# A change to a kernel

A Trainium2 kernel in raw Bass. Each change is traced through the code before it is run; then its result is given, and at the end why.

## The inputs

From the reference program:

~~~python
kernel_name = 'mk_adj_preln_d4_adj_r2_2b8be6'
~~~

The reference program's inputs, by name, type and shape:

~~~text
x: float32 [4096, 128]
adj: float32 [4096, 4096]
L0_gnn_gat_W: float32 [3, 128, 128]
L0_gnn_gat_a: float32 [3, 256, 1]
L0_gnn_edge_Wih: float32 [384, 128]
L0_gnn_edge_Whh: float32 [384, 128]
L0_gnn_edge_bih: float32 [384]
L0_gnn_edge_bhh: float32 [384]
L0_gnn_node_Wih: float32 [384, 128]
L0_gnn_node_Whh: float32 [384, 128]
L0_gnn_node_bih: float32 [384]
L0_gnn_node_bhh: float32 [384]
L1_gnn_weight: float32 [128, 128]
L1_gnn_bias: float32 [128]
L2_gnn_W: float32 [128, 128]
L2_gnn_attn_src: float32 [1, 128]
L2_gnn_attn_dst: float32 [1, 128]
L3_gnn_evals: float32 [4096]
L3_gnn_t: float32 [1]
~~~

## The kernel

This version passes the check below. Parts that the changes do not touch are left out, as marked.

~~~python
from contextlib import ExitStack, nullcontext
import concourse.bass as bass
from concourse import mybir
F32 = mybir.dt.float32
BF16 = mybir.dt.bfloat16
I32 = mybir.dt.int32
ALU = mybir.AluOpType
ACT = mybir.ActivationFunctionType
AX = mybir.AxisListType
P = 128
N = 4096
C = 128
T = N // P
CH = 512
Q = N // CH
B = CH // P
G = T // B
SLOT = B * CH
HALF = N // 2
HEADS = 3
N_LOADS = 18
STEPS = 2 * T
HRING = 5
FAR = 3e38
BIG = 1e30
FAR_UNIT = 2.0 ** 64
STEEP = 2.0 ** 126
NEAR_UNIT = 2.0 ** -64
TINY = 1e-15
MAXNORM = 1.0 - 1e-5
CLIP = 1.0 - 2.0 ** -23
SLOPE = 0.2
LINKS_3, LINKS_5 = 54, 13
NEG0 = 32
VC = 1 + 3 * 2 * HEADS
class Chain:
    def __init__(self, engine, sem):
        self.engine, self.sem, self.at, self.n = engine, sem, 0, 0
    def __call__(self, instruction):
        self.n += 1
        instruction.then_inc(self.sem, 1)
        self.engine.wait_ge(self.sem, self.at + self.n)
    def also(self, instruction):
        self.n += 1
        instruction.then_inc(self.sem, 1)
    def enter(self, i, per):
        self.kept, self.per = self.at + self.n, per
        self.at, self.n = i * per + self.kept, 0
    def leave(self, times):
        assert self.n == self.per, (self.n, self.per)
        self.at, self.n = self.kept + times * self.per, 0
class Count:
    def __init__(self):
        self.at, self.n = 0, 0
    def __call__(self):
        self.n += 1
        return self.at + self.n
    def enter(self, i, per):
        self.kept, self.per = self.at + self.n, per
        self.at, self.n = i * per + self.kept, 0
    def leave(self, times):
        assert self.n == self.per, (self.n, self.per)
        self.at, self.n = self.kept + times * self.per, 0
def s_flat(s, i):
    return s[:, 3 * i:3 * i + 3, :].rearrange("p a t -> p (a t)")
def build(nc, x, adj, adjT, diag, gatW, gatWT, gata, wih, whh, bih, bhh, w1, bias1, w2, att_s, att_d,
          evals, t_in, ident_in, notI_in, sel_in, out):
    PASS_EDGES, PASS_MAX, PASS_HYP, PASS_GATMAX, PASS_SPEC, PASS_BACK = range(6)
    used = [8 * p + 8 * (p > PASS_MAX) for p in range(6)]
    ctx = ExitStack()
    with ctx:
        def sb(name, shape, dt=F32):
            return ctx.enter_context(nc.sbuf_tensor(name, shape, dt))
        def sem(name):
            return ctx.enter_context(nc.semaphore(name))
        banks = [ctx.enter_context(nc.psum_tensor(f"bank{i}", [P, CH], F32)) for i in range(8)]
# ... lines 77 to 92 left out
        groups = [r.rearrange("p (b i) -> p b i", b=B) for r in ring]
        X = at(64, T, C)
        R = 80
        H = at(R, T, C)
        HT = at(R + 16, N)
        mask_pos = [at(R + 32 + 4 * i, B, CH, dt=BF16) for i in range(2)]
        mask_neg = [at(R + 40 + 4 * i, B, CH, dt=BF16) for i in range(2)]
        edge_rows = at(R + 66, 2 * P)[0:HEADS * T, :]
        sums = at(R + 72, N)
        gwT = at(R + 88, HEADS * C)
        V, VR = at(R + 90, T, 2 * HEADS), at(R + 91, T, 2 * HEADS)
        V19 = at(R + 92, T, VC, dt=BF16)
        gw = at(R + 104, HEADS * C)
        NM, DEN = at(R + 105.5, 2, T * HEADS), at(R + 106.25, 2, T * HEADS)
# ... lines 107 to 125 left out
        TMP = at(R + 48, T, C)
        ACC = at(R + 64, T, C)
# ... lines 128 to 139 left out
        not_i = sb("not_i", [P, P], BF16)
# ... lines 141 to 144 left out
        U = sb("U", [P, 2 * HEADS])
# ... lines 146 to 165 left out
        sup_d = nc.dram_tensor("sup_d", (P, CH + N), F32, kind="Internal").ap()
        hT_d = nc.dram_tensor("hT_d", (P, N), F32, kind="Internal").ap()
        e_d = nc.dram_tensor("e_d", (2 * HEADS, N), F32, kind="Internal").ap()
        nm_d = nc.dram_tensor("nm_d", (HEADS * T, P), F32, kind="Internal").ap()
        mask_d = nc.dram_tensor("mask_d", (STEPS, P, HALF), BF16, kind="Internal").ap()
        gat_d = nc.dram_tensor("gat_d", (3 * T, P), F32, kind="Internal").ap()
# ... lines 172 to 185 left out
        S = {n: sem(n) for n in names}
        loaded = [sem(f"tile_loaded{i}") for i in range(G)]
# ... lines 188 to 192 left out
        freed = [sem(f"tile_freed{i}") for i in range(G)]
# ... lines 194 to 197 left out
        def diagonal_blocks(slot):
            step = CH + P
            return arena[:, slot * SLOT:slot * SLOT + B * step].rearrange("p (b k) -> p b k", k=step)[:, :, 0:P]
        def settle(engine, name):
            engine.sem_inc(S[name], 1)
        block = ctx.enter_context(nc.Block())
        @block.sync
        def _(sp):
            def load(p, i, g, src):
                sp.wait_ge(freed[g], i + (used[p] + 1))
                sp.dma_start(groups[g], src).then_inc(loaded[g], 16)
# ... lines 209 to 214 left out
            for p in range(6):
                if p == PASS_MAX:
                    v = adjT.rearrange("(t p) i -> p t i", p=P)
                    for half in range(2):
                        with sp.Fori(0, 4) as i:
                            for g in range(G):
                                n = used[p] + half * 8 + g // 4 + 1
                                for slot, dst, src in (
                                        (g % 4, ring[g % 4], natural[:, bass.ds(i * G + g, 1), half * HALF:(half + 1) * HALF]
                                         .rearrange("p r j -> p (r j)")),
                                        (4 + g % 4, groups[4 + g % 4], v[:, B * g:B * g + B, bass.ds(i * CH + half * 4 * CH, CH)])):
                                    sp.wait_ge(freed[slot], i * 2 + n)
                                    sp.dma_start(dst, src).then_inc(loaded[slot], 16)
                    for n in range(STEPS):
                        half, t, slot = n // T, n % T, n % HRING
                        if n < HRING:
                            sp.wait_ge(freed[slot], used[PASS_HYP] + 1)
                        else:
                            sp.wait_ge(S["heads_ready"], HEADS * (n - HRING + 1))
# ... lines 234 to 236 left out
                elif p == PASS_GATMAX:
                    sp.wait_ge(S["even_mask_stored"], 16 * (STEPS // 2))
                    sp.wait_ge(S["odd_mask_stored"], 16 * (STEPS // 2))
                    for n in range(STEPS):
                        sp.wait_ge(freed[n % G], n // G + used[p] + 1)
                        sp.dma_start(not_positive[n % G], mask_d[n]).then_inc(loaded[n % G], 16)
                    for n in range(STEPS):
                        half, t, slot = n // T, n % T, n % G
                        if n < G:
                            sp.wait_ge(freed[slot], used[PASS_SPEC] + 1)
                        else:
                            sp.wait_ge(S["gat_w_ready"], n - G + 1)
                        sp.dma_start(ring[slot], adjT[t * P:(t + 1) * P, half * HALF:(half + 1) * HALF])\
                            .then_inc(gat_loaded[slot], 16)
                elif p in (PASS_SPEC, PASS_BACK):
                    for n in range(STEPS):
# ... lines 253 to 255 left out
                        else:
                            sp.wait_ge(freed[slot], used[p] + n // G + 1)
                        sp.dma_start(ring[slot], streams[p][t * P:(t + 1) * P, half * HALF:(half + 1) * HALF])\
                            .then_inc(loaded[slot], 16)
                else:
                    v = streams[p].rearrange("(t p) i -> p t i", p=P)
# ... lines 262 to 265 left out
        def _(pool):
# ... lines 267 to 276 left out
            for dst, src in loads:
                pool.dma_start(dst, src).then_inc(S["const_loaded"], 16)
            pool.wait_ge(S["turn_copied"], G)
            pool.dma_start(hT_d, HT).then_inc(S["hT_stored"], 16)
            pool.wait_ge(S["edge_rows_ready"], 1)
            for part in range(2):
# ... lines 283 to 287 left out
            def broadcast(first_row, half, place, signal):
                for h in range(HEADS):
                    pool.dma_start(e_bc[:, place * HEADS + h, :],
                                   e_d[first_row + h, half * HALF:(half + 1) * HALF].partition_broadcast(P))\
                        .then_inc(S[signal], 16)
# ... lines 293 to 297 left out
            for half in range(2):
# ... lines 299 to 303 left out
                for q in range(B * half, B * half + B):
                    for g in range(G):
                        if g == q:
                            pool.wait_ge(loaded[4 + q % 4], 16 * (used[PASS_MAX] + 2 * q + q // 4 + 1))
                            d = diagonal_blocks(4 + q % 4)
                            pool.tensor_tensor(d, d, not_i[:].unsqueeze(1).broadcast_to([P, B, P]), ALU.mult)\
# ... lines 310 to 327 left out
            for half in range(2):
                for h in range(HEADS):
                    if half == 0 and h == HEADS - 1:
                        pool.wait_ge(S["hw_turned"], G)
                    if half == 1:
                        pool.wait_ge(freed[5 + h], used[PASS_HYP] + 1)
                    pool.dma_start(nm_bc[half][h], nm_v[h, half * HALF:(half + 1) * HALF].partition_broadcast(P))\
                        .then_inc(nm_loaded[half], 16)
# ... lines 336 to 338 left out
            for i in range(Q // 2):
                pool.dma_start(HT[:, pieces[i]], hT_d[:, pieces[i]]).then_inc(cells_loaded[i], 16)
            pool.wait_ge(S["probs_free"], HEADS * STEPS + 4)
            pool.wait_ge(S["support_stored"], 16 * Q)
# ... lines 343 to 369 left out
        def _(pe):
            pe.wait_ge(S["first_loaded"], 64)
            pe.wait_ge(S["ones_ready"], 1)
            turned = [0]
            def turn(l):
                for k in range(G):
                    pe.wait_ge(S["h_ready"], G * l + k + 1)
                    if turned[0] >= 2:
                        pe.wait_ge(S["turn_copied"], turned[0] - 1)
                    for b in range(B):
                        last = pe.transpose(banks[turned[0] % 2][:, b * P:(b + 1) * P], H[:, B * k + b, :], ident[:])
                    last.then_inc(S["tiles_turned"], 1)
                    turned[0] += 1
                    yield k
            def project(k, w):
                pe.wait_ge(S["turn_copied"], G + k + 1)
                if k >= 2:
                    pe.wait_ge(S["mx_copied"], k - 1)
                for b in range(B):
                    t = B * k + b
                    last = pe.matmul(banks[2 + k % 2][:, b * P:(b + 1) * P], HT[:, t * P:(t + 1) * P], w,
                                     start=True, stop=True)
                last.then_inc(S["mx_done"], 1)
            def turn_chunk(q, u):
                pe.wait_ge(S["chunk_evacuated"], q + (8 * u + 1))
                for b in range(B):
                    last = pe.transpose(banks[1][:, b * P:(b + 1) * P], chunk[:, b * P:(b + 1) * P], ident[:])
                last.then_inc(S["chunk_turned"], 1)
            for h in range(HEADS):
                last = pe.matmul(banks[4][:, 2 * h:2 * h + 2], gwT[:, h * C:(h + 1) * C], ga[:, 2 * h:2 * h + 2],
                                 start=True, stop=True)
            last.then_inc(S["u_ready"], 1)
            pe.wait_ge(S["u_ready"], 2)
            def edge_values(k):
                pe.wait_ge(S["turn_copied"], k + 1)
                for t in range(B * k, B * k + B):
                    last = pe.matmul(banks[5][:, 6 * t:6 * t + 6], HT[:, t * P:(t + 1) * P], U[:], start=True, stop=True)
                last.then_inc(S["v_ready"], 1)
            for k in turn(0):
                if k:
                    edge_values(k - 1)
            edge_values(G - 1)
            pe.wait_ge(S["v19_ready"], 1)
            pe.wait_ge(S["const_loaded"], 16 * N_LOADS)
            def edge_columns(q):
                pe.wait_ge(S["sums_copied"], 2 * q + 2)
                for t in range(B * q, B * q + B):
                    last = pe.matmul(banks[6][:, 8 * t:8 * t + 7], sums[:, t * P:(t + 1) * P], sel[:, 0:7], start=True, stop=True)
                last.then_inc(S["edge_cols_summed"], 1)
            for q in range(Q):
                plus, minus = banks[(3, 0)[q % 2]], banks[(4, 1)[q % 2]]
                for g in range(G):
                    pe.wait_ge(S["masks_ready"], q * (2 * G) + 2 * (g + 1))
                    for b in range(B):
                        t = B * g + b
                        first, end = t == 0, t == T - 1
                        pe.matmul(plus[0:VC, :], V19[:, t, :], mask_pos[g % 2][:, b, :], start=first, stop=end)
                        last = pe.matmul(minus[NEG0:NEG0 + VC, :], V19[:, t, :], mask_neg[g % 2][:, b, :],
                                         start=first, stop=end)
                    last.then_inc(freed[g], 1)
                    if g == 2 and q:
                        edge_columns(q - 1)
            edge_columns(Q - 1)
            for part in range(2):
                pe.wait_ge(S["edge_values_scaled"], part + 1)
                last = pe.transpose(banks[7][0:HEADS * T, part * P:(part + 1) * P], nmf[:, part, :], ident[:])
            last.then_inc(S["edge_rows_turned"], 1)
            pe.sem_inc(S["support_copied"], 1)
            for q in range(Q):
                pe.wait_ge(S["support_copied"], q + 1)
                for g in range(G):
                    pe.wait_ge(loaded[4 + g % 4], 16 * (used[PASS_MAX] + 2 * q + g // 4 + 1))
                    if g == q:
                        pe.wait_ge(S["diagonal_ready"], q + 1)
                    for b in range(B):
                        t = B * g + b
                        last = pe.matmul(banks[2][:], H[:, t, :], groups[4 + g % 4][:, b, :], start=(t == 0), stop=(t == T - 1))
                    last.then_inc(freed[4 + g % 4], 1)
            pe.wait_ge(S["den_ready"], 2)
            pe.transpose(banks[0][0:HEADS * T, 0:P], nmf[:, 2, :], ident[:]).then_inc(S["nm_turned"], 1)
            pe.wait_ge(S["support_copied"], Q + 1)
            def turn_group(k):
                if k >= 2:
                    pe.wait_ge(S["hw_turn_copied"], k - 1)
                for b in range(B):
                    last = pe.transpose(banks[3 + k % 2][:, b * P:(b + 1) * P], H[:, B * k + b, :], ident[:])
                last.then_inc(S["hw_turned"], 1)
            turn_group(0)
            turn_group(1)
            for k in range(G):
                pe.wait_ge(S["hw_turn_copied"], k + 1)
                for t in range(B * k, B * k + B):
                    if t >= 2:
                        pe.wait_ge(S["hw_copied"], t - 1)
                    pe.matmul(banks[1 + t % 2][:, 0:HEADS * C], hT_pair[k % 2][:, (t - B * k) * P:(t - B * k + 1) * P], gw,
                              start=True, stop=True).then_inc(S["hw_ready"], 1)
                if k + 2 < G:
                    turn_group(k + 2)
# ... lines 468 to 475 left out
            def gates(q, cell):
# ... lines 477 to 489 left out
                pe.matmul(bank[2][:], wx[cell][:, 2 * C:], xin, start=True, stop=True)
                pe.matmul(bank[3][:], wh[cell][:, 2 * C:], HT[:, chunk_q], start=True, stop=True).then_inc(S["gates_done"], 1)
            def turn_gru(q):
                pe.wait_ge(S["gru_out"], min(2 * q + 3, 2 * Q))
                for b in range(B):
                    last = pe.transpose(banks[3][:, b * P:(b + 1) * P], so[q % 2][:, b * P:(b + 1) * P], ident[:])
                last.then_inc(S["gru_turned"], 1)
# ... lines 497 to 508 left out
            def turn_normalised(q):
                pe.wait_ge(S["h_ready"], q + (2 * G + 1))
                for b in range(B):
                    last = pe.transpose(banks[5][:, b * P:(b + 1) * P], h4[:, b, :], ident[:])
                last.then_inc(S["tiles_turned"], 1)
            def project_chunk(q):
                pe.wait_ge(S["turn_copied"], q + (2 * G + 1))
                for b in range(B):
                    last = pe.matmul(banks[6][:, b * P:(b + 1) * P], hT4[:, b * P:(b + 1) * P], w2s[:], start=True, stop=True)
                last.then_inc(S["mx_done"], 1)
            def hyperbolic(q, first):
                if not first:
                    pe.wait_ge(S["chunk_evacuated"], q)
                for g in range(G):
# ... lines 523 to 526 left out
                    elif g == 7:
                        project_chunk(q - 1)
                    pe.wait_ge(loaded[g], q * 16 + 16 * (used[PASS_HYP] + 1))
                    for b in range(B):
                        last = pe.matmul(banks[0][:], M1[:, B * g + b, :], groups[g][:, b, :],
                                         start=(g == 0 and b == 0), stop=(g == G - 1 and b == B - 1))
                    last.then_inc(freed[g], 1)
                turn_chunk(q, 0)
            hyperbolic(0, True)
# ... lines 536 to 546 left out
            def turn_quarter(half, b):
                q = B * half + b
                pe.wait_ge(S["chunk_evacuated"], 8 + q + 1)
                if q >= 2:
                    pe.wait_ge(S["chunk_stored"], Q + q - 1)
                for k in range(B):
                    last = pe.transpose(banks[2 + b % 2][:, k * P:(k + 1) * P], out_c[:, b * CH + k * P:b * CH + (k + 1) * P], ident[:])
                last.then_inc(S["chunk_turned"], 1)
            def turn_denominators(half):
                pe.wait_ge(S["den_out"], half + 1)
                if half:
                    pe.wait_ge(S["acc_used"], half)
                for k in range(B):
                    last = pe.transpose(banks[4][:, k * P:(k + 1) * P], den_c[:, k * P:(k + 1) * P], ident[:])
                last.then_inc(S["den_turned"], 1)
# ... lines 562 to 582 left out
            def turn_result(u, half, b):
                q, bank = B * half + b, banks[B * half + b % 2]
                pe.wait_ge(S["chunk_evacuated"], 8 * u + q + 1)
                if b >= 2 and u == 2:
                    pe.wait_ge(S["chunk_stored"], u * Q + q - 1)
                elif b >= 2:
                    pe.wait_ge(S["ready_to_store"], q - 1)
                for k in range(B):
                    last = pe.transpose(bank[:, k * P:(k + 1) * P], out_c[:, b * CH + k * P:b * CH + (k + 1) * P], ident[:])
                last.then_inc(S["chunk_turned"], 1)
            def stream(p, u, stationary):
                for n in range(STEPS):
# ... lines 595 to 601 left out
                    if t == 0 and (u, half) == (3, 1):
                        pe.wait_ge(S["chunk_stored"], 3 * Q)
                    pe.wait_ge(loaded[slot], 16 * (used[p] + n // G + 1))
                    for b in range(B):
                        last = pe.matmul(banks[B * half + b][:], stationary[:, t, :], ring[slot][:, b * CH:(b + 1) * CH],
                                         start=(t == 0), stop=(t == T - 1))
                    last.then_inc(freed[slot], 1)
                    if 3 <= t < 3 + B:
                        if half:
                            turn_result(u, 0, t - 3)
                        elif u == 3:
                            turn_result(2, 1, t - 3)
            stream(PASS_SPEC, 2, H)
            stream(PASS_BACK, 3, M1)
            for b in range(B):
                turn_result(3, 1, b)
        @block.scalar
        def _(act):
            def root(l, q):
                act.wait_ge(S["ln_var"], q + (G * l + 1))
                act.activation(ln[:, 1, :], ln[:, 0, :], ACT.Sqrt).then_inc(S["ln_sd"], 1)
            def turn_copy(l, k):
                act.wait_ge(S["tiles_turned"], G * l + k + 1)
                act.activation(HT[:, k * CH:(k + 1) * CH], banks[(G * l + k) % 2][:], ACT.Copy)\
                    .then_inc(S["turn_copied"], 1)
            def evacuate(q, p, u):
                act.wait_ge(freed[G - 1], q + (used[p] + 2))
                act.activation(chunk, banks[0][:], ACT.Copy).then_inc(S["chunk_evacuated"], 1)
                act.wait_ge(S["chunk_turned"], q + (8 * u + 1))
            for q in range(Q):
                root(0, q)
                if q == 0:
                    act.wait_ge(S["u_ready"], 1)
                    act.activation(U[:], banks[4][:, 0:6], ACT.Copy).then_inc(S["u_ready"], 1)
                else:
                    turn_copy(0, q - 1)
            turn_copy(0, Q - 1)
            act.wait_ge(S["v_ready"], G)
            act.activation(V.rearrange("p t v -> p (t v)"), banks[5][:, 0:6 * T], ACT.Copy).then_inc(S["v_copied"], 1)
            act.wait_ge(S["sums_cleared"], 1)
            for q in range(Q):
                cols = slice(q * CH, (q + 1) * CH)
                act.wait_ge(freed[G - 1], q + 2)
                act.activation(sums[0:VC, cols], banks[(3, 0)[q % 2]][0:VC, :], ACT.Copy).then_inc(S["sums_copied"], 1)
                act.activation(sums[NEG0:NEG0 + VC, cols], banks[(4, 1)[q % 2]][NEG0:NEG0 + VC, :], ACT.Copy,
                               accum_out=negatives[NEG0:NEG0 + VC, q:q + 1]).then_inc(S["sums_copied"], 1)
            act.wait_ge(S["edge_rows_turned"], 1)
            act.activation(edge_rows, banks[7][0:HEADS * T, 0:2 * P], ACT.Copy).then_inc(S["edge_rows_ready"], 1)
            roots, tanhs, logs = Count(), Count(), Count()
            def row_root(s_, a, b_):
                act.wait_ge(S["norms_ready"], roots())
                act.activation(s_[:, b_, :], s_[:, a, :], ACT.Sqrt).then_inc(S["norms_rooted"], 1)
            def row_tanh(s_, a, b_):
                act.wait_ge(S["tanh_in"], tanhs())
                act.activation(s_[:, b_, :], s_[:, a, :], ACT.Tanh).then_inc(S["tanh_out"], 1)
            def row_log(s_):
                act.wait_ge(S["log_in"], logs())
                act.activation(s_[:, 11, :], s_[:, 11, :], ACT.Ln).then_inc(S["log_out"], 1)
            row_root(s, 13, 13)
            row_tanh(s, 14, 14)
            for part in range(4):
                with act.Fori(0, 2) as i:
                    for g in range(G):
                        if g % 2 == 0:
                            slot = (g + 1) % 4
                            act.wait_ge(loaded[slot], i * 32 + 16 * (used[PASS_MAX] + 4 * part + (g + 1) // 4 + 1))
                            if part in (0, 3):
                                act.wait_ge(S["blocks_cleared"], i * G + (2 * G * (part // 3) + g + 2))
# ... lines 670 to 682 left out
                        if g in (1, 6):
                            with act.If(i) if part == 0 else nullcontext():
                                if g == 1:
                                    act.wait_ge(freed[G - 1], i * 2 + (used[PASS_MAX] + 4 * part + 1))
                                    act.activation(sup_c, banks[2][:], ACT.Copy).then_inc(S["support_copied"], 1)
                                else:
                                    act.wait_ge(S["support_stored"], i * 16 + 2 * part * 16)
                                    settle(act, "act_settled")
            act.wait_ge(freed[G - 1], used[PASS_HYP] + 1)
            act.activation(sup_c, banks[2][:], ACT.Copy).then_inc(S["support_copied"], 1)
            act.wait_ge(S["row_max_final"], 1)
            act.activation(s_flat(s, 0), s_flat(s, 0), ACT.Exp).then_inc(S["den_scaled"], 1)
# ... lines 695 to 699 left out
            act.wait_ge(S["nm_turned"], 1)
            act.activation(rows[:], banks[0][0:HEADS * T, 0:P], ACT.Copy).then_inc(S["nm_rows_ready"], 1)
            for t in range(T):
                act.wait_ge(S["hw_ready"], t + 1)
                act.activation(hW[:, t, :], banks[1 + t % 2][:, 0:HEADS * C], ACT.Copy).then_inc(S["hw_copied"], 1)
            act.wait_ge(S["flag_ready"], 1)
            signed = act.value_load(flag_i[NEG0:NEG0 + 1, 0:1], min_val=0, max_val=1)
            def copy_heads(half):
                act.wait_ge(S["probs_free"], HEADS * T * (half + 1) + 4)
                for b in range(B):
                    last = act.activation(attT[half][:, b * CH:(b + 1) * CH], banks[B * half + b][:], ACT.Copy, scale=1.0 / HEADS)
                last.then_inc(S["att_copied"], 1)
# ... lines 712 to 729 left out
            def scale_chunk(q):
                act.wait_ge(S["gru_turned"], q + 1)
                if q:
                    act.wait_ge(S["x_added"], q)
                for b in range(B):
                    last = act.activation(x_add[:, b * C:(b + 1) * C], banks[3][:, b * C:(b + 1) * C], ACT.Copy,
                                          scale=dg[:, B * q + b:B * q + b + 1])
                last.then_inc(S["gru_scaled"], 1)
            def relu_chunk(q):
                act.wait_ge(S["ln_factors"], q + 1)
                for b in range(B):
                    t = B * q + b
                    last = act.activation(H[:, t, :], X[:, t, :], ACT.Relu, bias=ln[:, 2, b:b + 1], scale=ln[:, 1, b:b + 1])
                last.then_inc(S["h_ready"], 1)
                act.wait_ge(S["h_ready"], G + q + 1)
            squared = Count()
            def row_squares(i, rows_of, q):
                n = squared()
                if n > 1:
                    act.wait_ge(S["squares_ready"], n - 1)
                for b in range(B):
                    t = B * q + b
                    last = act.activation(junk[:, b, :], rows_of[:, t, :], ACT.Square, accum_out=s[:, i, t:t + 1])
                last.then_inc(S["squares_ready"], 1)
# ... lines 754 to 778 left out
            def project_copy(k):
                act.wait_ge(S["mx_done"], k + 1)
                act.activation(M1[:, B * k:B * k + B, :].rearrange("p b c -> p (b c)"), banks[2 + k % 2][:], ACT.Copy)\
                    .then_inc(S["mx_copied"], 1)
                act.wait_ge(S["mx_copied"], k + 1)
                row_squares(5, M1, k)
# ... lines 785 to 795 left out
            with act.Fori(0, Q) as q:
                for c, per in ((roots, 2), (tanhs, 2), (logs, 1)):
                    c.enter(q, per)
                evacuate(q, PASS_HYP, 0)
                act.activation(acc4.rearrange("p b c -> p (b c)"), banks[1][:], ACT.Copy).then_inc(S["chunk_stored"], 1)
                row_root(s4, 3, 4)
                row_root(s4, 5, 6)
# ... lines 803 to 806 left out
                act.wait_ge(S["tiles_turned"], q + (2 * G + 1))
                act.activation(hT4, banks[5][:], ACT.Copy).then_inc(S["turn_copied"], 1)
                act.wait_ge(S["mx_done"], q + (G + 1))
                act.activation(M2[:, bass.ds(q * B, B), :].rearrange("p b c -> p (b c)"), banks[6][:], ACT.Copy)\
# ... lines 811 to 813 left out
            act.wait_ge(S["gat_cols_turned"], 2)
            act.activation(rows[0:T, :], banks[2][0:T, 0:P], ACT.Copy).then_inc(S["gat_rows_ready"], 1)
            act.wait_ge(S["gat_cols_turned"], 3)
            act.wait_ge(S["gat_rows_stored"], 16)
            act.activation(rows[0:2 * T, :], banks[2][0:2 * T, 0:P], ACT.Copy).then_inc(S["gat_rows_ready"], 1)
            act.wait_ge(S["first_dst_loaded"], 32)
            def slopes(n):
                half, t = n // T, n % T
                if n >= 4:
                    act.wait_ge(S["gat_w_free"], n - 3)
                if n == T:
                    act.wait_ge(S["dst_loaded"], 32)
                act.activation(gat_p[n % 4], dst_all[1][:, half * HALF:(half + 1) * HALF], ACT.Identity, scale=1.0,
                               bias=s[:, 8, t:t + 1]).then_inc(S["gat_slope_ready"], 1)
            def copy_out(half):
                act.wait_ge(S["gat_w_free"], T * (half + 1))
                if half:
                    act.wait_ge(S["chunk_turned"], Q + B)
                for b in range(B):
                    act.activation(out_c[:, b * CH:(b + 1) * CH], banks[((0, 1, 2, 3), (5, 6, 7, 0))[half][b]][:], ACT.Copy)\
                        .then_inc(S["chunk_evacuated"], 1)
            def copy_denominators(half):
                if half:
                    act.wait_ge(S["den_turned"], half)
                else:
                    act.wait_ge(S["den_cleared"], 1)
                for b in range(B):
                    last = act.activation(den_c[32 * b:32 * b + 1, :], banks[(4, 1)[half]][32 * b:32 * b + 1, :], ACT.Copy)
                last.then_inc(S["den_out"], 1)
            def store_quarter(q):
                act.wait_ge(S["chunk_turned"], q + (8 + 1))
                act.activation(ACC[:, q * B:q * B + B, :].rearrange("p b c -> p (b c)"), banks[2 + q % 2][:], ACT.Copy)\
                    .then_inc(S["chunk_stored"], 1)
            def store_denominators(half):
                act.wait_ge(S["den_turned"], half + 1)
                act.activation(s[:, 6, T // 2 * half:T // 2 * (half + 1)].rearrange("p (b k) -> p b k", b=B),
                               banks[4][:].rearrange("p (k b z) -> p b k z", k=B, b=B)[:, :, :, 0], ACT.Copy).then_inc(S["acc_used"], 1)
            slopes(0)
            slopes(1)
# ... lines 853 to 887 left out
            def copy_result(p, u, half):
                act.wait_ge(freed[G - 1], used[p] + B * (half + 1) + 1)
                act.wait_ge(S["chunk_turned"], 8 * u + B * half)
                for b in range(B):
                    act.activation(out_c[:, b * CH:(b + 1) * CH], banks[B * half + b][:], ACT.Copy)\
                        .then_inc(S["chunk_evacuated"], 1)
            def scale_result(half):
                for q in range(B * half, B * half + B):
                    act.wait_ge(S["chunk_turned"], 8 * 2 + q + 1)
                    for k in range(B):
                        last = act.activation(M1[:, B * q + k, :], banks[B * half + q % 2][:, k * C:(k + 1) * C], ACT.Copy,
                                              scale=s[:, 7, B * q + k:B * q + k + 1])
                    last.then_inc(S["chunk_stored"], 1)
# ... lines 901 to 906 left out
        def _(dve):
# ... lines 908 to 910 left out
            def sc(i):
                return s[:, i, :]
            def ts(o, a, s1, s2, op0, op1=ALU.bypass):
                ch(v.tensor_scalar(o, a, s1, s2, op0, op1) if s2 is not None else v.tensor_scalar(o, a, s1, None, op0))
            def tt(o, a, b_, op):
                ch(v.tensor_tensor(o, a, b_, op))
            def x_tile(q, b):
                return X[:, bass.ds(q * B + b, 1), :].rearrange("p b c -> p (b c)")
            def variances(l, q):
                settle(dve, "dve_settled")
                for b in range(B):
                    (ch if b == B - 1 else ch.also)(v.bn_stats(bn[:, b, :], x_tile(q, b)))
                settle(dve, "dve_settled")
                for b in range(B):
                    (ch if b == B - 1 else ch.also)(v.bn_aggr(mv[:, b, :], bn[:, b, :]))
                v.tensor_scalar(ln[:, 0, :], mv[:, :, 1], 1e-5, None, ALU.add).then_inc(S["ln_var"], 1)
            def factors(l, q, last=True):
                r, nb = ln[:, 1, :], ln[:, 2, :]
                dve.wait_ge(S["ln_sd"], q + (G * l + 1))
                if last:
                    dve.wait_ge(S["h_ready"], q + G * l)
                ch(v.reciprocal(r, r))
                tt(ln[:, 3, :], r, r, ALU.mult)
                ch(v.scalar_tensor_tensor(ln[:, 3, :], ln[:, 3, :], -0.5, ln[:, 0, :], ALU.mult, ALU.mult))
                ch(v.scalar_tensor_tensor(r, ln[:, 3, :], 1.5, r, ALU.add, ALU.mult))
                final = v.scalar_tensor_tensor(nb, mv[:, :, 0], -1.0, r, ALU.mult, ALU.mult)
                if last:
                    final.then_inc(S["ln_factors"], 1)
                    dve.wait_ge(S["ln_factors"], q + (1 if l == 1 else Q + 1))
                else:
                    ch(final)
            def normalise(l, q, h_of):
                r, nb = ln[:, 1, :], ln[:, 2, :]
                factors(l, q, last=False)
                for b in range(B):
                    (ch if b == B - 1 else ch.also)(v.tensor_scalar(h_of[:, b, :], x_tile(q, b), r[:, b:b + 1], nb[:, b:b + 1],
                                                                    ALU.mult, ALU.add))
                v.tensor_scalar(h_of, h_of, 0.0, None, ALU.max).then_inc(S["h_ready"], 1)
                dve.wait_ge(S["h_ready"], q + (G * l + 1))
            for q in range(Q):
                if q % 2 == 0:
                    dve.wait_ge(x_loaded[q // 2], 16)
                variances(0, q)
                normalise(0, q, H[:, B * q:B * q + B, :])
            ch(v.memset(V19, 1.0))
            v.memset(sums, 0.0).then_inc(S["sums_cleared"], 1)
            dve.wait_ge(S["v_copied"], 1)
            for part in range(3):
                src = V if part == 0 else VR
                dst = V19[:, :, 1 + 6 * part:7 + 6 * part]
                if part < 2:
                    ch(v.tensor_copy(dst, src))
                    tt(VR, src, dst, ALU.subtract)
                else:
                    v.tensor_copy(dst, src).then_inc(S["v19_ready"], 1)
            dve.wait_ge(S["first_loaded"], 64)
            for q in range(Q):
                for g in range(G):
                    dve.wait_ge(loaded[g], q * 16 + 16)
                    if q == g:
                        d = diagonal_blocks(g)
                        ch(v.tensor_tensor(d, d, not_i[:].unsqueeze(1).broadcast_to([P, B, P]), ALU.mult))
                    if g >= 2:
                        dve.wait_ge(freed[g - 2], q + 2)
                    else:
                        dve.wait_ge(freed[g + 6], q + 1)
                    v.tensor_scalar(mask_pos[g % 2], groups[g], 0.0, None, ALU.is_gt).then_inc(S["masks_ready"], 1)
                    v.tensor_scalar(mask_neg[g % 2], groups[g], 0.0, None, ALU.is_lt)\
                        .then_inc(S["masks_ready"], 1)
            dve.wait_ge(S["const_loaded"], 16 * N_LOADS)
            dve.wait_ge(freed[G - 1], Q + 1)
            dve.wait_ge(S["edge_cols_summed"], Q)
            linear = banks[6][:, 0:8 * T].rearrange("p (t k) -> p t k", k=8)[:, :, 0:7]
            ch(v.tensor_copy(ecol[:, :, 0:7], linear))
            ch(v.scalar_tensor_tensor(ecol[:, :, 0:7], ecol[:, :, 0:7], SLOPE, linear, ALU.mult, ALU.max))
            edge_values = nmf[:].rearrange("p a (h t) -> p a t h", h=HEADS)
            v.tensor_scalar(edge_values[:, 0], ecol[:, :, 0:HEADS], -NEAR_UNIT, None, ALU.mult).then_inc(S["edge_values_scaled"], 1)
            tt(ecol[:, :, 4:7], ecol[:, :, 4:7], ecol[:, :, 0:HEADS], ALU.subtract)
            v.tensor_scalar(edge_values[:, 1], ecol[:, :, 4:7], -NEAR_UNIT, None, ALU.mult).then_inc(S["edge_values_scaled"], 1)
            at_count = slice(NEG0, NEG0 + 1)
            dve.wait_ge(S["sums_copied"], 2 * Q)
            ch(v.tensor_reduce(flag[at_count, :], negatives[at_count, :], AX.X, ALU.max))
            ts(flag[at_count, :], flag[at_count, :], 1.0, None, ALU.min)
            v.tensor_copy(flag_i[at_count, :], flag[at_count, :]).then_inc(S["flag_ready"], 1)
            dve.wait_ge(S["flag_ready"], 1)
            any_negative = dve.value_load(flag_i[NEG0:NEG0 + 1, 0:1], min_val=0, max_val=1)
            roots, tanhs, logs = Count(), Count(), Count()
            def rooted(ins):
                ins.then_inc(S["norms_ready"], 1)
                dve.wait_ge(S["norms_rooted"], roots())
            def tanhed(ins):
                ins.then_inc(S["tanh_in"], 1)
                dve.wait_ge(S["tanh_out"], tanhs())
# ... lines 1004 to 1021 left out
            def over(s_, o, a, b_):
                ch(v.reciprocal(s_[:, 12, :], s_[:, b_, :]))
                tt(s_[:, o, :], s_[:, a, :], s_[:, 12, :], ALU.mult)
# ... lines 1025 to 1038 left out
            def maxima_part(part, link, signed):
# ... lines 1040 to 1043 left out
                elif part % 2 == 0:
                    dve.wait_ge(S["second_broadcast" if half else "e_broadcast"], 16 * HEADS)
                with dve.Fori(0, 2) as i:
                    link.enter(i, (G // 2 + G + 2 * G * HEADS if signed else G // 2) + 1)
                    for g in range(G):
                        half_rows = ring[g % 4]
                        for k in (g, g + 1) if g % 2 == 0 else ():
                            dve.wait_ge(loaded[k % 4], i * 32 + 16 * (used[PASS_MAX] + 4 * part + k // 4 + 1))
                            if on_diagonal:
                                settle(dve, "dve_settled")
                                d = ring_all[:, bass.ds(i * (G * P) + (k % 4 * SLOT + k * P), P)]
                                v.tensor_tensor(d, d, not_i[:], ALU.mult).then_inc(S["blocks_cleared"], 1)
                        if on_diagonal:
                            dve.wait_ge(S["blocks_cleared"], i * G + (2 * G * half + g + 1))
# ... lines 1058 to 1104 left out
            v.tensor_tensor(f1.rearrange("p (h t) -> p h t", h=HEADS), by_head[:, 0], NM[:, 1, :].rearrange(rt, h=HEADS),
                            ALU.subtract).then_inc(S["row_max_final"], 1)
            dve.wait_ge(S["den_scaled"], 2)
            tt(f0.rearrange("p (h t) -> p h t", h=HEADS), f0.rearrange("p (h t) -> p h t", h=HEADS),
# ... lines 1109 to 1112 left out
            dve.wait_ge(S["den_scaled"], 3)
            v.tensor_tensor(nmf[:, 2, :], nmf[:, 0, :], nmf[:, 1, :], ALU.subtract).then_inc(S["den_ready"], 1)
            dve.wait_ge(S["logits_used"], 2 * T * HEADS + 3)
            for k in range(G):
# ... lines 1117 to 1123 left out
            def begin_tile(n, link):
                half, t, tile = n // T, n % T, ring[n % HRING]
                dve.wait_ge(heads_loaded[n % HRING], 16 * (n // HRING + 1))
                if t == 0:
                    dve.wait_ge(nm_loaded[half], 16 * HEADS)
                if t // (T // 2) == half:
                    d = tile[:, t % (T // 2) * P:(t % (T // 2) + 1) * P]
                    link(v.tensor_tensor(d, d, not_i[:], ALU.mult))
# ... lines 1132 to 1148 left out
            def heads_pass(link, signed):
                if not signed:
                    v.sem_inc(S["last_exponents_ready"], STEPS)
                for k in range(2):
                    exponents(k, link, signed)
                for k in range(HEADS * STEPS):
                    dve.wait_ge(S["probs_ready"], k + 1)
                    v.tensor_tensor(probs[k % 4], probs[k % 4], ring[k // HEADS % HRING], ALU.mult)\
                        .then_inc(S["heads_ready"], 1)
                    if k + 2 < HEADS * STEPS:
                        exponents(k + 2, link, signed)
# ... lines 1160 to 1193 left out
            def squares(o, a, tmp):
                tt(tmp, a, a, ALU.mult)
                rooted(v.tensor_reduce(o, tmp, AX.X, ALU.add))
# ... lines 1197 to 1238 left out
                def factor(i):
                    return sc(i)[:, tiles].unsqueeze(2).broadcast_to([P, B, C])
# ... lines 1241 to 1244 left out
            def c4(i):
                return s4[:, i, :]
            def wide4(col):
                return col.unsqueeze(2).broadcast_to([P, B, C])
# ... lines 1249 to 1312 left out
            def scores(n):
                half, t, buf = n // T, n % T, gat_p[n % 4]
                if n == T:
                    dve.wait_ge(S["dst_loaded"], 32)
                dve.wait_ge(S["gat_slope_ready"], n + 1)
                v.scalar_tensor_tensor(buf, dst_all[0][:, half * HALF:(half + 1) * HALF], s[:, 0, t:t + 1], buf,
                                       ALU.add, ALU.max).then_inc(S["gat_logit_ready"], 1)
# ... lines 1320 to 1355 left out
def kernel(**inputs):
# ... lines 1357 to 1361 left out
    def cols(a, n):
        return np.ascontiguousarray(a.reshape(n, P).T)
    def row(a):
        return np.ascontiguousarray(np.broadcast_to(a.reshape(1, C), (P, C)))
    not_i = np.ones((P, 15 * P), ml_dtypes.bfloat16)
# ... lines 1367 to 1369 left out
    for part in range(3):
# ... lines 1371 to 1391 left out
    aps = [nc.dram_tensor(f"in_{k}", a.shape, mybir.dt.from_np(a.dtype), kind="ExternalInput").ap() for k, a in arrays.items()]
    out = nc.dram_tensor("out_x", (N, C), F32, kind="ExternalOutput").ap()
# ... lines 1394 to 1397 left out
~~~

## The check

Each version is built for the chip and then run in the instruction-level simulator with its race detector on. The run must end, and the outputs must be finite and agree with the reference within bounds. A version can fail by a data race, a semaphore race, a deadlock, NaN or inf, wrong values, a read of memory that it has not written, or a refusal by the build. The simulator fills memory that was never written with NaN and refuses most reads of bytes that still belong to an earlier tile.

## Change 1, to the kernel above

~~~diff
--- before.py
+++ after.py
@@ -405,11 +405,24 @@
                 for t in range(B * k, B * k + B):
                     last = pe.matmul(banks[5][:, 6 * t:6 * t + 6], HT[:, t * P:(t + 1) * P], U[:], start=True, stop=True)
                 last.then_inc(S["v_ready"], 1)
+            def edge_group(q, g):
+                plus, minus = banks[(3, 0)[q % 2]], banks[(4, 1)[q % 2]]
+                if q == 0:
+                    pe.wait_ge(S["v19_ready"], g + 1)
+                pe.wait_ge(S["masks_ready"], q * (2 * G) + 2 * (g + 1))
+                for b in range(B):
+                    t = B * g + b
+                    first, end = t == 0, t == T - 1
+                    pe.matmul(plus[0:VC, :], V19[:, t, :], mask_pos[g % 2][:, b, :], start=first, stop=end)
+                    last = pe.matmul(minus[NEG0:NEG0 + VC, :], V19[:, t, :], mask_neg[g % 2][:, b, :],
+                                     start=first, stop=end)
+                last.then_inc(freed[g], 1)
             for k in turn(0):
                 if k:
                     edge_values(k - 1)
+                if k >= 3:
+                    edge_group(0, k - 3)
             edge_values(G - 1)
-            pe.wait_ge(S["v19_ready"], 1)
             pe.wait_ge(S["const_loaded"], 16 * N_LOADS)
             def edge_columns(q):
                 pe.wait_ge(S["sums_copied"], 2 * q + 2)
@@ -417,16 +430,8 @@
                     last = pe.matmul(banks[6][:, 8 * t:8 * t + 7], sums[:, t * P:(t + 1) * P], sel[:, 0:7], start=True, stop=True)
                 last.then_inc(S["edge_cols_summed"], 1)
             for q in range(Q):
-                plus, minus = banks[(3, 0)[q % 2]], banks[(4, 1)[q % 2]]
-                for g in range(G):
-                    pe.wait_ge(S["masks_ready"], q * (2 * G) + 2 * (g + 1))
-                    for b in range(B):
-                        t = B * g + b
-                        first, end = t == 0, t == T - 1
-                        pe.matmul(plus[0:VC, :], V19[:, t, :], mask_pos[g % 2][:, b, :], start=first, stop=end)
-                        last = pe.matmul(minus[NEG0:NEG0 + VC, :], V19[:, t, :], mask_neg[g % 2][:, b, :],
-                                         start=first, stop=end)
-                    last.then_inc(freed[g], 1)
+                for g in range(G - 3 if q == 0 else 0, G):
+                    edge_group(q, g)
                     if g == 2 and q:
                         edge_columns(q - 1)
             edge_columns(Q - 1)
@@ -628,6 +633,10 @@
                 act.wait_ge(freed[G - 1], q + (used[p] + 2))
                 act.activation(chunk, banks[0][:], ACT.Copy).then_inc(S["chunk_evacuated"], 1)
                 act.wait_ge(S["chunk_turned"], q + (8 * u + 1))
+            def copy_values(k):
+                act.wait_ge(S["v_ready"], k + 1)
+                act.activation(V[:, B * k:B * k + B, :].rearrange("p t v -> p (t v)"),
+                               banks[5][:, 6 * B * k:6 * B * k + 6 * B], ACT.Copy).then_inc(S["v_copied"], 1)
             for q in range(Q):
                 root(0, q)
                 if q == 0:
@@ -635,9 +644,11 @@
                     act.activation(U[:], banks[4][:, 0:6], ACT.Copy).then_inc(S["u_ready"], 1)
                 else:
                     turn_copy(0, q - 1)
+                if q >= 2:
+                    copy_values(q - 2)
             turn_copy(0, Q - 1)
-            act.wait_ge(S["v_ready"], G)
-            act.activation(V.rearrange("p t v -> p (t v)"), banks[5][:, 0:6 * T], ACT.Copy).then_inc(S["v_copied"], 1)
+            copy_values(Q - 2)
+            copy_values(Q - 1)
             act.wait_ge(S["sums_cleared"], 1)
             for q in range(Q):
                 cols = slice(q * CH, (q + 1) * CH)
@@ -947,36 +958,49 @@
                                                                     ALU.mult, ALU.add))
                 v.tensor_scalar(h_of, h_of, 0.0, None, ALU.max).then_inc(S["h_ready"], 1)
                 dve.wait_ge(S["h_ready"], q + (G * l + 1))
+            ch(v.memset(V19, 1.0))
+            v.memset(sums, 0.0).then_inc(S["sums_cleared"], 1)
+            def split_values(k):
+                dve.wait_ge(S["v_copied"], k + 1)
+                tiles = slice(B * k, B * k + B)
+                for part in range(3):
+                    src = V[:, tiles, :] if part == 0 else VR[:, tiles, :]
+                    dst = V19[:, tiles, 1 + 6 * part:7 + 6 * part]
+                    if part < 2:
+                        ch(v.tensor_copy(dst, src))
+                        tt(VR[:, tiles, :], src, dst, ALU.subtract)
+                    else:
+                        v.tensor_copy(dst, src).then_inc(S["v19_ready"], 1)
+            def edge_masks(q, g):
+                dve.wait_ge(loaded[g], q * 16 + 16)
+                if q == g:
+                    d = diagonal_blocks(g)
+                    ch(v.tensor_tensor(d, d, not_i[:].unsqueeze(1).broadcast_to([P, B, P]), ALU.mult))
+                if g >= 2:
+                    dve.wait_ge(freed[g - 2], q + 2)
+                elif q:
+                    dve.wait_ge(freed[g + 6], q + 1)
+                v.tensor_scalar(mask_pos[g % 2], groups[g], 0.0, None, ALU.is_gt).then_inc(S["masks_ready"], 1)
+                v.tensor_scalar(mask_neg[g % 2], groups[g], 0.0, None, ALU.is_lt)\
+                    .then_inc(S["masks_ready"], 1)
             for q in range(Q):
                 if q % 2 == 0:
                     dve.wait_ge(x_loaded[q // 2], 16)
                 variances(0, q)
+                if q == 2:
+                    dve.wait_ge(S["first_loaded"], 64)
+                if q >= 2:
+                    edge_masks(0, q - 2)
                 normalise(0, q, H[:, B * q:B * q + B, :])
-            ch(v.memset(V19, 1.0))
-            v.memset(sums, 0.0).then_inc(S["sums_cleared"], 1)
-            dve.wait_ge(S["v_copied"], 1)
-            for part in range(3):
-                src = V if part == 0 else VR
-                dst = V19[:, :, 1 + 6 * part:7 + 6 * part]
-                if part < 2:
-                    ch(v.tensor_copy(dst, src))
-                    tt(VR, src, dst, ALU.subtract)
-                else:
-                    v.tensor_copy(dst, src).then_inc(S["v19_ready"], 1)
-            dve.wait_ge(S["first_loaded"], 64)
-            for q in range(Q):
+                if q >= 2:
+                    split_values(q - 2)
+            split_values(Q - 2)
+            edge_masks(0, Q - 2)
+            split_values(Q - 1)
+            edge_masks(0, Q - 1)
+            for q in range(1, Q):
                 for g in range(G):
-                    dve.wait_ge(loaded[g], q * 16 + 16)
-                    if q == g:
-                        d = diagonal_blocks(g)
-                        ch(v.tensor_tensor(d, d, not_i[:].unsqueeze(1).broadcast_to([P, B, P]), ALU.mult))
-                    if g >= 2:
-                        dve.wait_ge(freed[g - 2], q + 2)
-                    else:
-                        dve.wait_ge(freed[g + 6], q + 1)
-                    v.tensor_scalar(mask_pos[g % 2], groups[g], 0.0, None, ALU.is_gt).then_inc(S["masks_ready"], 1)
-                    v.tensor_scalar(mask_neg[g % 2], groups[g], 0.0, None, ALU.is_lt)\
-                        .then_inc(S["masks_ready"], 1)
+                    edge_masks(q, g)
             dve.wait_ge(S["const_loaded"], 16 * N_LOADS)
             dve.wait_ge(freed[G - 1], Q + 1)
             dve.wait_ge(S["edge_cols_summed"], Q)
~~~

### Trace

1. The hunks in order.
- PE: `edge_group(q, g)` replaces the inline mask matmuls (banks 3/0 and 4/1, `V19`, masks, `freed[g]`). Groups 0..4 of q=0 run inside `turn(0)`. `v19_ready` is waited on per group.
- PE main loop: q=0 starts at G-3=5.
- ACT: `copy_values(k)` copies 24 columns of bank 5 into `V`, once per group, and increments `v_copied` 8 times.
- ACT loop: `copy_values(q-2)` follows `turn_copy(0,q-1)`, and the last two copies follow the loop.
- DVE: the memsets of `V19` and `sums` move to the front; `split_values(k)` and `edge_masks(q,g)` are interleaved with the layer norm; the `freed[g+6]` wait is dropped at q=0.

2. Does the interleaving deadlock?
- First trips: PE k=1 runs `edge_values(0)` after `turn_copied` 1, giving `v_ready` 1. ACT q=2 runs `root`, `turn_copy(0,1)` and `copy_values(0)`, giving `v_copied` 1. DVE q=2 runs `edge_masks(0,0)` (`masks_ready` 2), `normalise`, then `split_values(0)` (`v19_ready` 1). PE k=3 runs `edge_group(0,0)`, which needs exactly those values.
- Middle trip, DVE q=5: `edge_masks(0,3)` waits `freed[1]` >= 2. That comes from PE k=4, which needs `h_ready` 5, `turn_copied` 4, `v19_ready` 2 and `masks_ready` 4. All are produced by trips up to 4.
- Last trips: `split_values(6)` needs `v_copied` 7, which needs `tiles_turned` 8 and `v_ready` 7, both from PE k=7. `edge_masks(0,6)` needs `freed[4]` 2 from `edge_group(0,4)`, whose `v19_ready` 5 and `masks_ready` 10 come from DVE q=6. `split_values(7)` needs `edge_values(7)`, which waits `turn_copied` 8. `edge_masks(0,7)` needs `edge_group(0,5)`, with `v19_ready` 6 and `masks_ready` 12 from q=7.
- No cycle is found.

3. Are the mask buffers reused safely? For q=0, g=2 the wait `freed[0]` >= 2 is met by the PE's group 0, since the loader's `i + (used[p] + 1)` shows a starting value of 1. Groups 0 and 1 are first uses of the two buffers, so the dropped wait guards no earlier read. At q=1, g=0, `freed[6]` >= 2 covers group 6 of q=0. `not_i` is covered by `first_loaded` 64 at q=2, ahead of `edge_masks(0,0)`. This closes.

4. Does any group read `V19` too early? The memset is waited on through `ch`. `split_values(k)` writes tiles 4k..4k+3 only, and its last copy increments `v19_ready` after two completed pairs. Group k waits for k+1, and later splits touch other tiles. In the main loop q=0 runs groups 5, 6 and 7 with the same wait, so every group of q=0 is covered before q=1. `VR` is written under `ch` before it is read. This closes with `if q == 0: pe.wait_ge(S["v19_ready"], g + 1)`.

5. Layer-norm scratch: `edge_masks` sits between `ln_var` and `factors` and writes neither `ln` nor `mv`. `factors` waits `ln_sd` q+1, which ACT gives after reading `ln[:,0,:]`. The bare `ln_var` write is therefore ordered before DVE reads it. The early `sums` memset is at R+72..R+88, and X, H, HT and the masks lie outside it. The aliases in the left-out address lines cannot be checked. ACT still waits `sums_cleared`.

6. Banks 0, 1, 3 and 4: the turn uses 0 and 1, and the early groups accumulate in 3 and 4. Bank 4 held the U product, and PE waits `u_ready` 2, ACT's copy, before `turn(0)`. At q=1 banks 0 and 1 are taken after `edge_values(7)` waited `turn_copied` 8, so ACT has finished both. At q=2, bank 3 is reused after `edge_columns(0)` waited `sums_copied` 2. The interleaved start flags act on other banks, and the Trainium skill (PSUM) limits the clearing of written bits to the bank addressed. This closes.

7. Bank 5: does ACT still read it only when PE is finished with it? The removed line was `act.wait_ge(S["v_ready"], G)`, after which no `edge_values` write remained. The new line is `act.wait_ge(S["v_ready"], k + 1)`.
- Take q=4. ACT runs `turn_copy(0,3)`, raising `turn_copied` to 4, and then `copy_values(2)`, which waits `v_ready` 3 and reads columns 48..71 of bank 5.
- PE k=4 transposes after `h_ready` 5 and `turn_copied` 3, then runs `edge_values(3)`, which waits `turn_copied` 4 and writes columns 72..95 of bank 5.
- `turn_copied` 4 is raised before `copy_values(2)` starts, so it does not order them.

8. Does another edge order that pair? `h_ready` 5 is `normalise(4)`, which waits `ln_sd` 5, that is `root(0,4)`, earlier on ACT than the copy. Before it DVE ran `split_values(1)`, which proves `v_copied` 2, so `copy_values(1)` is ordered. `copy_values(2)` is awaited only by `split_values(2)`, after `normalise(4)`. PE's own `v19_ready` waits up to there cover still earlier groups. In the other direction, the copy needs `v_ready` 3, while `edge_values(3)` makes it 4. No edge exists either way. The same holds for q=2..7. At the tail, `copy_values(6)` and `edge_values(7)` both hang on `turn_copied` 8 and are unordered too. `copy_values(7)` is safe because nothing writes bank 5 after it in this phase.

9. Do disjoint columns excuse this? The Trainium skill (PSUM) says that a TensorE write and a ScalarE read on one bank and quadrant collide even at disjoint columns, and that guarding must be by bank and quadrant. Both accesses span all 128 partitions of bank 5, so neither columns nor quadrants save the pair. No bytes overlap, so the values would be right if the two do not meet in time. In likely timing DVE does mask work and a normalise between `root(0,q)` and `h_ready` q+1, and `edge_group(0,4)` precedes `edge_values(7)`. An actual overlap is therefore unlikely, though nothing forbids it.

10. Operands: the `V` slice is a contiguous 24 fp32 per partition and matches the bank-5 slice. PSUM to SBUF on ACT is legal, and the DVE 3-D slices address the same tensors with the same dtypes. Whether left-out lines wait on `v_copied` cannot be seen.

11. Counts, lifetimes and waits otherwise close. The one fault found is the unordered bank-5 pair `copy_values(q-2)` against `edge_values(q-1)`: a bank conflict left open by semaphores, present from q=2. It would be met as a race if order by bank is demanded; if only a real overlap in time or shared bytes counts, the version would likely pass. The forecast is a data race, held with moderate confidence.

Verdict before the run: it fails with a data race (chance of passing: 45 in 100).

### Result

The version failed with a data race.

~~~text
PsumBankConflict: PSUM bank conflict (core 0): PE WRITE(bank5) and the earlier Activation READ(bank5) both use PSUM bank 5, partitions 0-31, and nothing orders them: the earlier instruction is Activation instruction #7 and engine PE is only synchronized with Activation instructions through #6.
Prior Instruction I-5325 : ACT Activation wait:S[v_ready]>=1 out=[dt.float32@arena_set+43520:[[48384, 128], [1, 24]]] in=[dt.float32@bank5_set:[[512, 128], [1, 24]], 0, 1, 0] func=ActivationFunctionType.Copy  update:S[v_copied]++1
Current Instruction I-1433 :  PE Matmult wait:S[turn_copied]>=2 out=[dt.float32@bank5_set+24:[[512, 128], [1, 6]]] in=[dt.float32@U_set:[[6, 128], [1, 6]], dt.float32@arena_set+25088:[[48384, 128], [1, 128]]] start_tensor_calc=True stop_tensor_calc=True tile_size=(128, 128) tile_position=(0, 0) 
~~~

## Trying a fix

Steps 7 to 9 already found this fault: `copy_values(0)`, Activation instruction #7, reads bank 5 unordered against `edge_values(1)` at column 24, since `turn_copied` 2 proves only #6. Each later group must wait for the preceding copy's `v_copied`.

~~~diff
--- before.py
+++ after.py
@@ -402,4 +402,6 @@
             pe.wait_ge(S["u_ready"], 2)
             def edge_values(k):
+                if k:
+                    pe.wait_ge(S["v_copied"], k)
                 pe.wait_ge(S["turn_copied"], k + 1)
                 for t in range(B * k, B * k + B):
~~~

With `v_copied` at k, copies 0 to k-1 have read bank 5 before group k writes it, the tail pair included; `v_ready` orders the other direction. The new risk is a cycle, but `copy_values(k - 1)` needs only `v_ready` k and `turn_copy(0, k)`, whose transposes PE has already issued, and `root(0, k + 1)`, whose `ln_var` precedes the `h_ready` already awaited. At the tail no further root is needed. A left-out alias of the early memsets remains the main doubt. Chance of passing: 86 in 100.

The patched version passed the check.

The pass bears out the missing edge as the cause. The patch cures it: each group of writes after the first follows the previous copy. "Each later group must wait for the preceding copy's `v_copied`" holds only while both stay in bank 5. No left-out alias of the early memsets failed the run; the patched version was not run on a chip.

## Why change 1 failed

The rule comes from the message and the Trainium skill (PSUM): TensorE writes and ScalarE reads on one bank and quadrant must be ordered, even at disjoint columns. Before the change `act.wait_ge(S["v_ready"], G)` put the single read after every write. On a chip an actual overlap raises the collision error and can corrupt the read; neither run shows whether these two would meet in time there.

The trace in hindsight. Steps 7 to 9 decided it and hold. The message names the first pair of the series; the worked case in step 7 is a later instance. The result settles the doubt left in steps 9 and 11: the checker asks for an ordering, so an unlikely overlap in time did not save the version. The patched version's pass agrees with steps 2 to 6, which found no cycle and no other unordered pair. The aliases in step 5 and possible waits on `v_copied` in step 10 rest on left-out lines; neither run contradicts them.

To carry over. When one PSUM read taken after all the writes is split into per-group reads interleaved with further matmuls, check that each next write to that bank is ordered after the earlier read, or goes to another bank or to other quadrants. Disjoint columns within a bank are not enough.
